# A change to a kernel

A Trainium2 kernel in raw Bass. Each change is traced through the code before it is run; then its result is given, and at the end why.

## The inputs

The reference program's inputs, by name, type and shape:

~~~text
L0_attn_x: float32 [16, 256, 128]
L0_attn_W_qkv: float32 [128, 384]
L0_attn_ln_gamma: float32 [8]
L0_attn_ln_beta: float32 [8]
L0_attn_W_proj: float32 [128, 128]
L0_attn_b_proj: float32 [128]
L0_ffn_Win: float32 [128, 64]
L0_ffn_bin_: float32 [64]
L0_ffn_W1: float32 [64, 16]
L0_ffn_b1: float32 [64, 16]
L0_ffn_W2: float32 [64, 16]
L0_ffn_b2: float32 [64]
L0_ffn_Wout: float32 [64, 128]
L0_ffn_bout: float32 [128]
L1_attn_Wq: float32 [128, 128]
L1_attn_bq: float32 [128]
L1_attn_Wk: float32 [128, 128]
L1_attn_bk: float32 [128]
L1_attn_Wv: float32 [128, 128]
L1_attn_bv: float32 [128]
L1_attn_Wo: float32 [128, 128]
L1_attn_bo: float32 [128]
L1_ffn_gamma: float32 [128]
L1_ffn_beta: float32 [128]
L1_ffn_w_q: float32 [2048, 128]
L1_ffn_keys: float32 [8, 32, 2, 128]
L1_ffn_key_in: float32 [1024, 128]
L1_ffn_key_out: float32 [1024, 128]
~~~

## The kernel

This version passes the check below. Parts that the changes do not touch are left out, as marked.

~~~python
import concourse.bass as bass
from concourse import mybir
from contextlib import ExitStack
import numpy as np
P = 128
D = 128
BATCH, SEQ = 16, 256
T = BATCH * SEQ
NT = T // P
HEADS, HD = 16, 8
WIN = 64
GT = 4
NG = NT // GT
GW = GT * P
NP_ = NT // 2
# ... lines 16 to 24 left out
SLOTS = 64
PAIRS = HEADS // 2
def build(nc, A, out):
# ... lines 28 to 30 left out
    X = mybir.AxisListType.X
    ctx = ExitStack()
    with ctx:
        def sb(name, shape):
            return ctx.enter_context(nc.sbuf_tensor(name, shape, fp32))
        def sem(name):
            return ctx.enter_context(nc.semaphore(name))
        def sems(stage, names):
            return {n: sem(f"{stage}_{n}") for n in names.split()}
        x_sb = sb("x_sb", [P, NT, D])
        xT = sb("xT", [P, T])
        ident = sb("ident", [P, P])
        hmask = sb("hmask", [P, HEADS])
# ... lines 44 to 51 left out
        xn = sb("xn", [P, 2, GT, D])
# ... lines 53 to 60 left out
        wout2 = sb("wout2", [P, D])
        w2o = sb("w2o", [P, JPE, D])
        bout_bc = sb("bout_bc", [P, D])
        ffn_add = sb("ffn_add", [P, D])
        wqkv = sb("wqkv", [P, 3 * D])
        wproj = sb("wproj", [P, D])
        bproj_bc = sb("bproj_bc", [P, D])
# ... lines 68 to 73 stand in the diff
        w1T = sb("w1T", [P, 4, D])
        bqc = sb("bqc", [P, 1])
        bkc = sb("bkc", [P, 1])
        bq_bc = sb("bq_bc", [P, D])
        upper = sb("upper", [P, P])
        slots = sb("slots", [P, SLOTS])
        bv_bc = sb("bv_bc", [P, D])
        bo_bc = sb("bo_bc", [P, D])
# ... lines 82 to 84 left out
        kout = sb("kout", [P, NCH, D])
# ... lines 86 to 89 left out
        def cut(at, *shape):
            n = int(np.prod(shape))
            v = work[:, at:at + n]
            if len(shape) == 2:
                v = v.rearrange("p (a b) -> p a b", b=shape[1])
            if len(shape) == 3:
                v = v.rearrange("p (a b c) -> p a b c", b=shape[1], c=shape[2])
            if len(shape) == 4:
                v = v.rearrange("p (a b c d) -> p a b c d", b=shape[1], c=shape[2], d=shape[3])
            return v, at + n
        bank = [ctx.enter_context(nc.psum_tensor(f"bank{i}", [P, 512], fp32)) for i in range(8)]
# ... lines 101 to 104 left out
        s_out = sem("s_out")
        s_go = sem("s_go")
        s_set = sem("s_set")
        s_setp = sem("s_setp")
        s_ps = sem("s_ps")
# ... lines 110 to 117 stand in the diff
        last_x = {0: (s_x, 16 * NG)}
        last_x[1] = (ff["x"], 2 + NG)
        last_x[2] = (L0["x"], NP_)
        last_x[3] = (ff["x"], 2 + 2 * NG)
        last_x[4] = (pk["x"], 1 + NT)
        last_x[5] = (L1["x"], 1 + NP_)
# ... lines 124 to 145 left out
        sq1, o = cut(0, 2, SEQ)
        n2, o = cut(o, 2, SEQ)
        n2w, o = cut(o, 2, SEQ)
        m8, o = cut(o, 2, 8)
        selT, o = cut(o, 2, SEQ)
        sel, o = cut(o, 2, 2, P)
        rk, o = cut(o, 2, BATCH * HEADS)
        ones, o = cut(o, P)
# ... lines 154 to 165 stand in the diff
        mx1, o = cut(o, PAIRS)
        rec1, o = cut(o, PAIRS, 2)
        assert o <= 26000, o
        NPAIR = NT // 2
        bnst, o = cut(0, 8, 6)
# ... lines 171 to 217 left out
        def _(sp):
# ... lines 219 to 265 left out
            ov = out.rearrange("b (c p) d -> p (b c) d", p=P)
# ... lines 267 to 288 left out
                    nc.gpsimd.tensor_copy(xs0[:, par, :], xT[:, bass.ds(u * SEQ, SEQ)]).then_inc(s["xs"], 1)
# ... lines 290 to 303 left out
                nc.gpsimd.tensor_copy(xs1, xT[:, 0:SEQ]).then_inc(s["xs"], 1)
                with pool.Fori(1, NP_) as b:
                    pool.wait_ge(s["qv"], b)
                    nc.gpsimd.tensor_copy(xs1, xT[:, bass.ds(b * SEQ, SEQ)]).then_inc(s["xs"], 1)
# ... lines 308 to 310 left out
                    nc.gpsimd.tensor_copy(xs5, xT[:, bass.ds(p * 2 * P, 2 * P)]).then_inc(s["xs"], 1)
# ... lines 312 to 341 left out
        def _(dve):
            dve.sem_inc(pk["x"], 1)
            dve.sem_inc(ff["x"], 2)
            dve.sem_inc(L0["sub"], 4)
            dve.sem_inc(L0["on"], 1)
            dve.sem_inc(L1["x"], 1)
            def setup_ffn():
                dve.wait_ge(s_wf, 16 * NWF)
                nc.vector.tensor_scalar(b1e[:, :], w1c[:, :], bin2[:, 0:1], None, ALU.mult).then_inc(s_set, 1)
                dve.wait_ge(s_set, 1)
                nc.vector.tensor_tensor(b1e[:, :], b1e[:, :], b1c[:, :], ALU.add).then_inc(s_set, 1)
                nc.vector.tensor_copy(b2r[:, :], b2c[:, 0:1].to_broadcast([M_FF, P])).then_inc(s_set, 1)
                for j in range(JPE):
                    nc.vector.tensor_scalar(w2o[:, j, :], wout2[:, :], w2c[:, j:j + 1], None,
                                            ALU.mult).then_inc(s_set, 1)
                dve.wait_ge(s_ps, 1)
                nc.vector.tensor_tensor(ffn_add[:, :], bank[0][:, 0:D], bout_bc[:, :], ALU.add).then_inc(s_set, 1)
                dve.wait_ge(s_set, SET_FFN - 1)
                nc.vector.tensor_scalar(ffn_add[:, :], ffn_add[:, :], 0.5, None, ALU.mult).then_inc(s_set, 1)
            def setup_rest():
# ... lines 362 to 368 stand in the diff
                nc.vector.tensor_copy(w1T[:, :, :].rearrange("p a b -> p (a b)"), bank[1][:, :]).then_inc(s_set, 1)
                nc.vector.tensor_copy(keysT, bank[2][:, :]).then_inc(s_set, 1)
                for half in range(2):
                    nc.vector.tensor_copy(kinT[:, :, :, 16 * half:16 * (half + 1)].rearrange("p j c i -> p i c j"),
                                          bank[3 + half][:, :].rearrange("p (i c j) -> p i c j", c=4, j=NCH)).then_inc(s_set, 1)
# ... lines 374 to 378 left out
            def statistics(first, count, s, updated):
                dve.wait_ge(s["x"], updated)
                dve.sem_inc(s_go, 1)
                for t in range(count):
                    nc.vector.bn_stats(stats[:, bass.ds(first + t, 1), :],
                                       x_sb[:, bass.ds(first + t, 1), :]).then_inc(pr["stat"], 1)
            def prep(k):
# ... lines 386 to 391 left out
                even, odd = stats[:, :, 1], stats[:, :, 4]
                nc.vector.tensor_tensor(negmean[:, :], even, odd, ALU.add).then_inc(s["aggr"], 1)
                nc.vector.tensor_tensor(mdiff[:, :], even, odd, ALU.subtract).then_inc(s["aggr"], 1)
# ... lines 395 to 407 left out
                def normalise(n, par):
                    dve.wait_ge(s["tr"], base + n + 1)
                    for t in range(GT):
                        c = n * GT + t
                        last = nc.vector.tensor_scalar(xn[:, par, t, :], x_sb[:, bass.ds(c, 1), :],
                                                       negmean[:, bass.ds(c, 1)], rstd[:, bass.ds(c, 1)],
                                                       ALU.add, ALU.mult)
                    last.then_inc(s["xn"], 1)
# ... lines 416 to 418 left out
            def ffn(s, f):
# ... lines 420 to 433 left out
                def update(g, par):
                    dve.wait_ge(s["o"], base + g + 3)
                    dve.wait_ge(s["cb"], base + g + 1)
                    xg = x_sb[:, bass.ds(g * GT, GT), :].rearrange("p a b -> p (a b)")
                    nc.vector.scalar_tensor_tensor(xg, bank[4 + par][:, :], 0.5, xg, ALU.mult,
                                                   ALU.add).then_inc(s["x"], 1)
                    statistics(g * GT, GT, s, base + g + 3)
# ... lines 441 to 449 left out
            def l0(s):
# ... lines 451 to 485 left out
                def less_max(u, t):
                    for hh in range(2):
                        at = 4 * u + 2 * t + hh
                        dve.wait_ge(s["st"], at + 1)
                        sv = bank[2 * t + hh][:, :].rearrange("p (h k) -> p h k", k=WIN)
                        nc.vector.tensor_reduce(mx0[:, 2 * t + hh, :], sv, X, ALU.max).then_inc(s["mx"], 1)
                    for hh in range(2):
                        at = 4 * u + 2 * t + hh
# ... lines 494 to 500 left out
                def normalise(u):
                    dve.wait_ge(s["pv"], 2 * u + 4)
                    ov = bank[7][:, 0:288].rearrange("p (t h e) -> p t h e", t=2, e=HD + 1)
# ... lines 504 to 511 left out
                def update(u):
                    dve.wait_ge(s["y"], u + 1)
                    xu = x_sb[:, bass.ds(2 * u, 2), :].rearrange("p a b -> p (a b)")
                    nc.vector.tensor_tensor(xu, bank[6][:, 0:2 * P], xu, ALU.add).then_inc(s["x"], 1)
                    statistics(2 * u, 2, s, u + 1)
# ... lines 517 to 552 left out
            def l1(s):
                for half in range(2):
                    dve.wait_ge(s["pn"], half + 1)
                    nc.vector.tensor_copy(n2[:, half, :], bank[2 + half][:, 0:SEQ]).then_inc(s["nc"], 1)
                rounds = -(-TOP_U // 8)
                for r in range(rounds):
                    for half in range(2):
                        src = n2 if r == 0 else n2w
                        dve.wait_ge(s["nc"], half + 1)
                        if r:
                            dve.wait_ge(s["mr"], 4 * r - 2 + half + 1)
                        nc.vector.max(m8[:, half, :], src[:, half, :]).then_inc(s["mr"], 1)
                    if r < rounds - 1:
                        for half in range(2):
                            dve.wait_ge(s["mr"], 4 * r + half + 1)
                            nc.vector.match_replace(n2w[:, half, :], m8[:, half, :], (n2 if r == 0 else n2w)[:, half, :],
                                                    -1.0).then_inc(s["mr"], 1)
                dve.wait_ge(s["mr"], 4 * (rounds - 1) + 2)
                rank = (TOP_U - 1) % 8
                for half in range(2):
                    nc.vector.tensor_scalar(selT[:, half, :], n2[:, half, :], m8[:, half, rank:rank + 1], None,
                                            ALU.is_ge).then_inc(s["selT"], 1)
                dve.wait_ge(s["str"], 1)
# ... lines 576 to 582 stand in the diff
                    nc.vector.tensor_tensor(rk[:, c, :], bank[c][:, 0:BATCH * HEADS],
                                            sel[:, c, :, :].rearrange("p a b -> p (a b)"), ALU.mult).then_inc(s["mr"], 1)
# ... lines 585 to 601 stand in the diff
                            slots[:, :].unsqueeze(1).to_broadcast([P, HEADS, SLOTS]),
                            rk[:, c, bass.ds(b * HEADS, HEADS)].unsqueeze(2).to_broadcast([P, HEADS, SLOTS]),
# ... lines 604 to 630 stand in the diff
                                            ALU.mult).then_inc(s["rec"], 1)
                    dve.wait_ge(s["rec"], 2 * b + 2)
                    nc.vector.tensor_tensor(O1[:, :, 0:2 * HD].rearrange("p g (r d) -> p g r d", r=2),
# ... lines 634 to 669 stand in the diff
                for g in range(NG):
                    last = nc.vector.bn_stats(bnst[:, g, :], xT[:, g * GW:(g + 1) * GW])
                last.then_inc(s["bst"], 1)
                dve.wait_ge(s["bst"], f + 1)
                nc.vector.bn_aggr(bnmv, bnst.rearrange("p a b -> p (a b)")).then_inc(s["bag"], 1)
                dve.wait_ge(s["bag"], f + 1)
                nc.vector.tensor_scalar(bnve, bnmv[:, 1:2], LN_EPS, None, ALU.add).then_inc(s["bve"], 1)
# ... lines 677 to 679 left out
                nc.vector.tensor_tensor(bna, pg[:, :], bnrs, ALU.mult).then_inc(s["bsc"], 1)
                dve.wait_ge(s["bsc"], 2 * f + 1)
                nc.vector.tensor_tensor(bnrs, bnmv[:, 0:1], bna, ALU.mult).then_inc(s["brs"], 1)
                dve.wait_ge(s["brs"], 2 * f + 2)
                nc.vector.tensor_tensor(bnb, pb_[:, :], bnrs, ALU.subtract).then_inc(s["bsc"], 1)
                def front(n, par):
                    dve.wait_ge(s["sim"], base + n + 1)
                    dve.sem_inc(s_go, 1)
# ... lines 688 to 735 left out
                def rows(n, par):
# ... lines 737 to 758 left out
                def update(m, par):
                    dve.wait_ge(s["y"], base + m + 1)
                    xm = x_sb[:, bass.ds(m, 1), :].rearrange("p a b -> p (a b)")
                    nc.vector.scalar_tensor_tensor(xm, bank[6 + par][:, 0:D], 0.5, xm, ALU.mult,
                                                   ALU.add).then_inc(s["x"], 1)
                    if f == 0:
                        statistics(m, 1, s, m + 2)
# ... lines 766 to 799 left out
        def _(act):
# ... lines 801 to 810 left out
            def ffn(s, f):
                base = f * NG
                with act.Fori(0, NG // 2) as i:
                    for par in range(2):
# ... lines 815 to 817 left out
                        for j in list(range(JPE, NJ)) + list(range(JPE)):
                            nc.scalar.activation(h_ff[:, par, j, :], bank[2 + par][:, :], ACT.Relu,
                                                 bias=b1e[:, j:j + 1], scale=w1c[:, j:j + 1]).then_inc(s["h"], 1)
            def l0(s):
# ... lines 822 to 827 left out
                def keys(u):
                    act.wait_ge(s["qT"], u + 1)
                    act.wait_ge(s["kM"], u)
                    nc.scalar.activation(kR0, bank[4][:, 2 * P:4 * P], ACT.Copy).then_inc(s["kT"], 1)
                def exponentials(u, t):
                    for hh in range(2):
                        act.wait_ge(s["sub"], 4 * u + 2 * t + hh + 5)
                        nc.scalar.activation(E0[:, t, hh, :], E0[:, t, hh, :], ACT.Exp).then_inc(s["ex"], 1)
                def evacuate(u, t):
                    for hh in range(2):
                        act.wait_ge(s["pt"], 4 * u + 2 * t + hh + 1)
                        act.wait_ge(s["pv"], 2 * u + t + 1)
                        at = 8 * t + 4 * hh
                        nc.scalar.activation(PT0[:, at:at + 4, :].rearrange("p a b -> p (a b)"),
                                             bank[5 + hh][:, :], ACT.Copy).then_inc(s["pe"], 1)
                def outputs(u):
                    act.wait_ge(s["ot"], u + 1)
                    nc.scalar.activation(oT0, bank[5][:, 0:2 * P], ACT.Copy).then_inc(s["oe"], 1)
                def pair(u, back=True, one=True, two=True):
# ... lines 847 to 856 left out
                    if one:
                        exponentials(u + 1, 0)
                for u in range(2):
                    squares(u)
                    roots(u)
                    keys(u)
                exponentials(0, 0)
                pair(0, back=False)
                with act.Fori(0, NP_ // 2 - 2) as i:
                    pair(2 * i + 1)
                    pair(2 * i + 2)
                pair(NP_ - 3)
                pair(NP_ - 2, two=False)
                pair(NP_ - 1, one=False, two=False)
                outputs(NP_ - 1)
            def l1(s):
                with act.Fori(0, NP_ // 2) as i:
                    for par in range(2):
                        act.wait_ge(s["pq"], 2 * i + par + 1)
# ... lines 876 to 914 stand in the diff
                nc.scalar.activation(bnsd, bnve, ACT.Sqrt).then_inc(s["bsd"], 1)
                def exponentials(n, par):
                    act.wait_ge(s["cz"], base + n + 1)
                    nc.scalar.activation(cz.rearrange("p h k -> p (h k)"), cz.rearrange("p h k -> p (h k)"),
                                         ACT.Exp).then_inc(s["ez"], 1)
                    act.wait_ge(s["sr"], 2 * (base + n) + 2)
                    act.sem_inc(s_go, 1)
                    both = rows5[:, par, 1:3, :].rearrange("p b (k h r) -> p b k h r", h=PH, r=2)
                    for h in range(PH):
                        last = nc.scalar.activation(both[:, :, :, h, :], both[:, :, :, h, :], ACT.Exp,
                                                    bias=negT[:, par, h:h + 1])
                    last.then_inc(s["E"], 1)
                def scale(n, par):
                    act.wait_ge(s["rz"], base + n + 1)
                    act.sem_inc(s_go, 1)
                    ones = rows5[:, par, 0:4:3, :].rearrange("p b (k h r) -> p b k h r", h=PH, r=2)
                    for h in range(PH):
                        last = nc.scalar.activation(ones[:, :, :, h, :], ones[:, :, :, h, :], ACT.Copy,
# ... lines 933 to 943 left out
                def turn(p, gpar, u, n):
                    gelu(p, gpar, u)
                    gelu(p, gpar, u + 1)
                    exponentials(n, u // 2)
                    scale(n, u // 2)
# ... lines 949 to 973 left out
        def _(pe):
# ... lines 975 to 1043 left out
            def l0(s):
                def project(u, par):
                    pe.wait_ge(s["xs"], u + 1)
                    if not (isinstance(u, int) and u == 0):
                        pe.wait_ge(s["qT"], u)
                        pe.wait_ge(s["kT"], u)
                    for t in range(2):
                        last = nc.tensor.matmul(bank[4][:, t * 2 * D:(t + 1) * 2 * D], xs0[:, par, t * P:(t + 1) * P],
                                                wqkv[:, 0:2 * D], start=True, stop=True)
                    last.then_inc(s["qk"], 1)
# ... lines 1054 to 1069 left out
                def scores(u, par, t):
# ... lines 1071 to 1074 left out
                    for half in range(2):
                        keys = slice(t * P + half * WIN, t * P + (half + 1) * WIN)
                        for hh in range(2):
                            r = slice(hh * 64, (hh + 1) * 64)
                            mm = nc.tensor.matmul(bank[2 * t + hh][half * WIN:(half + 1) * WIN, :],
# ... lines 1080 to 1082 left out
                def turn(u, t):
                    for hh in range(2):
                        pe.wait_ge(s["ex"], 4 * u + 2 * t + hh + 1)
                        pe.wait_ge(s["pe"], 4 * u + 2 * t + hh + 1)
                        if t == 1 and hh == 1 and not (isinstance(u, int) and u == 0):
                            pe.wait_ge(s["x"], u)
                        for j in range(4):
                            last = nc.tensor.transpose(bank[5 + hh][:, j * P:(j + 1) * P],
                                                       E0[:, t, hh, j * P:(j + 1) * P], ident[:, :])
                        last.then_inc(s["pt"], 1)
                def weigh(u, par, t):
# ... lines 1094 to 1096 left out
                    vb = Vb0.rearrange("p a (w c) r e -> p a w c (r e)", w=4)
# ... lines 1098 to 1110 left out
                def outputs(u, last=False):
                    pe.wait_ge(s["oe"], u + 1)
                    pe.wait_ge(s["cb"], NG)
                    pe.wait_ge(s["pe"], 4 * u + 6 if last else 4 * u + 8)
                    for t in range(2):
                        last = nc.tensor.matmul(bank[6][:, t * D:(t + 1) * D], oT0[:, t * P:(t + 1) * P],
                                                wproj[:, :], start=True, stop=True)
                    last.then_inc(s["y"], 1)
# ... lines 1119 to 1155 left out
            def l1(s):
                pe.wait_ge(s_set, SET_W1T)
                for half in range(2):
                    for b in range(8):
                        n = half * 8 + b
                        par = n % 2
                        if n >= 2:
                            pe.wait_ge(s["psq"], n - 1)
                        nc.tensor.matmul(bank[par][:, 0:SEQ], w1T[:, 0, :], xT[:, n * SEQ:(n + 1) * SEQ],
                                         start=True, stop=True).then_inc(s["pq"], 1)
                        if b >= 1:
                            pe.wait_ge(s["psq"], n)
                            nc.tensor.matmul(bank[2 + half][:, 0:SEQ], headsel[:, b - 1, :], sq1[:, 1 - par, :],
                                             start=(b == 1), stop=False).then_inc(s["sq_used"], 1)
                    pe.wait_ge(s["psq"], half * 8 + 8)
                    nc.tensor.matmul(bank[2 + half][:, 0:SEQ], headsel[:, 7, :], sq1[:, 1, :], start=False,
                                     stop=True).then_inc(s["sq_used"], 1)
                    pe.wait_ge(s["sq_used"], 2 + half * 8 + 8)
                    pe.sem_inc(s["pn"], 1)
                pe.wait_ge(s["selT"], 2)
                for c in range(2):
                    for half in range(2):
                        last = nc.tensor.transpose(bank[4][:, (2 * c + half) * P:(2 * c + half + 1) * P],
                                                   selT[:, half, c * P:(c + 1) * P], ident[:, :])
                last.then_inc(s["str"], 1)
                pe.wait_ge(s["sel"], 2)
                picked = sel.rearrange("p c a b -> p c (a b)")
                nc.tensor.matmul(bank[0][:, 0:BATCH * HEADS], upper[:, :], picked[:, 0, :], start=True, stop=True)
# ... lines 1184 to 1295 stand in the diff
                    pe.wait_ge(s["zt"], f * NPAIR + p + 1)
                    if not (f == 0 and isinstance(p, int) and p + par == 0):
                        pe.wait_ge(s["O"], 2 * (base + 2 * p + par))
                    pe.sem_inc(s_go, 1)
                    z = zT[:, par * P:(par + 1) * P]
                    nc.tensor.matmul(bank[0][:, :], z, weff[:, :], start=True, stop=True)
                    nc.tensor.matmul(bank[1][:, :], z, weffk[:, :], start=True, stop=True).then_inc(s["sim"], 1)
                def experts(p, u):
                    unit = 4 * (f * NPAIR + p) + u
                    pe.wait_ge(s["xs"], f * NPAIR + p + 1)
                    if not (f == 0 and isinstance(p, int) and p == 0 and u < 2):
                        pe.wait_ge(s["g"], unit - 1)
                    pe.sem_inc(s_go, 1)
# ... lines 1309 to 1328 left out
                def outputs(m, par):
                    if not (f == 0 and isinstance(m, int) and m < 2):
                        pe.wait_ge(s["x"], base + m)
                    pe.wait_ge(s["cg"], 2 * (base + m) + 2)
                    pe.sem_inc(s_go, 1)
                    for j in range(NCH):
                        last = nc.tensor.matmul(bank[6 + par][:, 0:D],
                                                cg[:, par, :].rearrange("p (t j) -> p j t", j=NCH)[:, j, :],
                                                kout[:, j, :], start=(j == 0), stop=(j == NCH - 1))
                    last.then_inc(s["y"], 1)
# ... lines 1339 to 1362 left out
            pe.sem_inc(L1["sq_used"], 2)
            pe.sem_inc(L0["pv"], 2)
# ... lines 1365 to 1407 left out
~~~

## The check

Each version is built for the chip and then run in the instruction-level simulator with its race detector on. The run must end, and the outputs must be finite and agree with the reference within bounds. A version can fail by a data race, a semaphore race, a deadlock, NaN or inf, wrong values, a read of memory that it has not written, or a refusal by the build. The simulator fills memory that was never written with NaN and refuses most reads of bytes that still belong to an earlier tile. The race detector takes semaphore waits and drains, with what follows from them, as order. Queue order serves between TensorE's matmuls and transposes, except in the row-tile case below; on another engine it does not order a compute instruction's write after an earlier compute instruction's read, whatever the distance. It also counts as data races, when nothing orders them, two engines on one PSUM bank and 32-partition quadrant, reads included; two matmuls from different row tiles of one tiling mode into one bank and quadrant; and two Pool instructions in which different Q7 cores both read or both write the same 16 partitions, the cores being counted from each operand's start partition. A wait on an engine's compute instruction covers its earlier compute instructions. Most reads of SBUF or PSUM bytes last written under another tensor's name are refused, padding included.

## Change 1, to the kernel above

~~~diff
--- before.py
+++ after.py
@@ -68,6 +68,7 @@
         gcol = sb("gcol", [P, 1])
         bcol = sb("bcol", [P, 1])
         hm8 = sb("hm8", [P, 8])
+        hm4 = sb("hm4", [P, 4])
         gk = sb("gk", [P, 8])
         bk = sb("bk", [P, 8])
         w1nat = sb("w1nat", [P, 4, D])
@@ -110,8 +111,8 @@
         pr = sems("pr", "stat aggr nm ve sd rstd xn tr ev sq")
         ff = sems("ff", "s h hs o cb x")
         L0 = sems("l0", "hm kM xs qk v cent sq rsum var sd rs qn qt qT kT st mx sub ex pt pe pv vb rec on ot oe y cb x")
-        L1 = sems("l1", "sq_used pq psq pn nc mr selT str sel rk rm xs S qv k Qn vb kT g QM sc mx ex sT sTe pt pe pv "
-                        "rec oz on sca oe y cb x")
+        L1 = sems("l1", "hm sq_used pq psq pn nc mr selT str sel rk rm xs S qv k Qn vb vz kT g QM sc mx ex sT sTa sTv pt "
+                        "pea pev pv oc bk rec oz on sca oe y cb x")
         pk = sems("pk", "bst bag bve bsd brs bsc xs zt sim m8 cand eq xm c8 fx xp gd nt sr cz ez z rz O E Os W T "
                         "tok o g cg y x dz")
         pk_dm = [sem("pk_dm0"), sem("pk_dm1")]
@@ -154,12 +155,13 @@
         xs1, o = cut(o, SEQ)
         S1, o = cut(o, 2, 2, HEADS * SLOTS)
         Qn, o = cut(o, 2, P)
-        QM1, o = cut(o, HEADS * SLOTS)
+        QM1, o = cut(o, 4 * SLOTS)
         kT1, o = cut(o, SEQ)
-        Vs1, o = cut(o, 4, HEADS, HD + 1)
+        Vs1, o = cut(o, 4, PAIRS, 32)
         E1, o = cut(o, PAIRS, SEQ)
         PT1, o = cut(o, PAIRS, 2, P)
-        ST1, o = cut(o, PAIRS, SEQ)
+        ST1, o = cut(o, 2, PAIRS, SEQ)
+        OT1, o = cut(o, 2 * P)
         OSTEP = 48
         O1, o = cut(o, PAIRS, OSTEP)
         oT1, o = cut(o, 2, P)
@@ -362,7 +364,10 @@
                 dve.wait_ge(s_w, 16 * NW)
                 nc.vector.tensor_reduce(hm8[:, :], hmask[:, :].rearrange("p (g j) -> p j g", j=8), X,
                                         ALU.add).then_inc(L0["hm"], 1)
+                nc.vector.tensor_reduce(hm4[:, :], hmask[:, :].rearrange("p (g j) -> p j g", j=4), X,
+                                        ALU.add).then_inc(L1["hm"], 1)
                 dve.wait_ge(L0["hm"], 1)
+                dve.wait_ge(L1["hm"], 1)
                 nc.vector.tensor_scalar(gk[:, :], hm8[:, :], gcol[:, 0:1], None, ALU.mult).then_inc(s_set, 1)
                 nc.vector.tensor_scalar(bk[:, :], hm8[:, :], bcol[:, 0:1], None, ALU.mult).then_inc(s_set, 1)
                 dve.wait_ge(s_ps, 2)
@@ -576,7 +581,11 @@
                 nc.vector.tensor_copy(sel.rearrange("p a b c -> p (a b c)"), bank[4][:, :]).then_inc(s["sel"], 1)
                 nc.vector.memset(ones, 1.0).then_inc(s["sel"], 1)
                 nc.vector.memset(O1, 0.0).then_inc(s["oz"], 1)
-                nc.vector.memset(Vs1[:, :, :, HD], 1.0).then_inc(s["vb"], 1)
+                nc.vector.memset(Vs1, 0.0).then_inc(s["vz"], 1)
+                dve.wait_ge(s["vz"], 1)
+                for r in range(2):
+                    last = nc.vector.memset(Vs1[:, :, :, r * (HD + 1) + HD], 1.0)
+                last.then_inc(s["vb"], 1)
                 dve.wait_ge(s["sel"], 2)
                 dve.wait_ge(s["rm"], 1)
                 for c in range(2):
@@ -585,17 +594,28 @@
                 dve.wait_ge(s["mr"], 4 * (rounds - 1) + 4)
                 for c in range(2):
                     nc.vector.tensor_scalar(rk[:, c, :], rk[:, c, :], -1.0, None, ALU.add).then_inc(s["rk"], 1)
+                def inside(b):
+                    return not isinstance(b, int) or 0 <= b < NP_
                 def project(b, par):
+                    if not inside(b):
+                        return
                     dve.wait_ge(s["qv"], b + 1)
                     qv = bank[7][:, :].rearrange("p (c j d) -> p c j d", c=2, j=2)
                     nc.vector.tensor_tensor(Qn, qv[:, :, 0, :], bq_bc[:, :].unsqueeze(1).to_broadcast([P, 2, D]),
                                             ALU.add).then_inc(s["Qn"], 1)
+                    if not (isinstance(b, int) and b < 2):
+                        dve.wait_ge(s["pv"], b - 1)
                     for c in range(2):
-                        last = nc.vector.tensor_tensor(Vs1[:, 2 * par + c, :, 0:HD],
-                                                       qv[:, c, 1, :].rearrange("p (h d) -> p h d", d=HD),
-                                                       bv_bc[:, :].rearrange("p (h d) -> p h d", d=HD), ALU.add)
+                        last = nc.vector.tensor_tensor(
+                            Vs1[:, 2 * par + c, :, 0:2 * (HD + 1)].rearrange("p g (r e) -> p g r e", r=2)[:, :, :, 0:HD],
+                            qv[:, c, 1, :].rearrange("p (g r d) -> p g r d", r=2, d=HD),
+                            bv_bc[:, :].rearrange("p (g r d) -> p g r d", r=2, d=HD), ALU.add)
                     last.then_inc(s["vb"], 1)
                 def one_hot(b, par):
+                    if not inside(b):
+                        return
+                    if not (isinstance(b, int) and b < 2):
+                        dve.wait_ge(s["sT"], 4 * b - 4)
                     for c in range(2):
                         last = nc.vector.tensor_tensor(
                             S1[:, par, c, :].rearrange("p (h s) -> p h s", s=SLOTS),
@@ -604,27 +624,39 @@
                             ALU.is_equal)
                     last.then_inc(s["S"], 1)
                 def gathered(b):
-                    for i in range(2):
-                        dve.wait_ge(s["g"], 2 * b + i + 1)
-                        nc.vector.scalar_tensor_tensor(
-                            QM1[:, 512 * i:512 * (i + 1)].rearrange("p (h s) -> p h s", s=SLOTS),
-                            bank[4 + i][:, :].rearrange("p (h s) -> p h s", s=SLOTS), HD ** -0.5,
-                            hmask[:, 8 * i:8 * i + 8].unsqueeze(2).to_broadcast([P, 8, SLOTS]),
-                            ALU.mult, ALU.mult).then_inc(s["QM"], 1)
-                def maxima(b):
-                    for i in range(4):
-                        dve.wait_ge(s["sc"], 4 * b + i + 1)
-                        nc.vector.tensor_reduce(mx1[:, 2 * i:2 * i + 2],
-                                                bank[i][:, :].rearrange("p (g k) -> p g k", k=SEQ), X,
-                                                ALU.max, negate=True).then_inc(s["mx"], 1)
-                def evacuate_slots(b):
-                    for i in range(4):
-                        dve.wait_ge(s["sT"], 4 * b + i + 1)
-                        nc.vector.tensor_copy(ST1[:, 2 * i:2 * i + 2, :].rearrange("p a b -> p (a b)"),
-                                              bank[4 + i % 2][:, :]).then_inc(s["sTe"], 1)
+                    if not inside(b):
+                        return
+                    dve.wait_ge(s["g"], b + 1)
+                    nc.vector.scalar_tensor_tensor(
+                        QM1.rearrange("p (j s) -> p j s", s=SLOTS),
+                        bank[1][:, 0:4 * SLOTS].rearrange("p (j s) -> p j s", s=SLOTS), HD ** -0.5,
+                        hm4[:, :].unsqueeze(2).to_broadcast([P, 4, SLOTS]),
+                        ALU.mult, ALU.mult).then_inc(s["QM"], 1)
+                def maximum(b, i):
+                    if not inside(b):
+                        return
+                    dve.wait_ge(s["sc"], 4 * b + i + 1)
+                    nc.vector.tensor_reduce(mx1[:, 2 * i:2 * i + 2],
+                                            bank[i][:, :].rearrange("p (g k) -> p g k", k=SEQ), X,
+                                            ALU.max, negate=True).then_inc(s["mx"], 1)
+                def slots_3(b, par):
+                    if not inside(b):
+                        return
+                    dve.wait_ge(s["sT"], 4 * b + 3)
+                    nc.vector.tensor_copy(ST1[:, par, 6:8, :].rearrange("p a b -> p (a b)"),
+                                          bank[5][:, :]).then_inc(s["sTv"], 1)
+                def evacuate(b, i):
+                    if not inside(b):
+                        return
+                    dve.wait_ge(s["pt"], 4 * b + 2 - i)
+                    nc.vector.tensor_copy(PT1[:, 2 * i:2 * i + 2, :, :].rearrange("p a b c -> p (a b c)"),
+                                          bank[4 + i][:, :]).then_inc(s["pev"], 1)
                 def normalise(b):
-                    dve.wait_ge(s["pv"], b + 1)
-                    ov = bank[6][:, 0:PAIRS * 18].rearrange("p (g r e) -> p g r e", g=PAIRS, e=HD + 1)
+                    if not inside(b):
+                        return
+                    dve.wait_ge(s["bk"], b + 1)
+                    ov = bank[6][:, 0:2 * P].rearrange("p (g e) -> p g e", e=32)[:, :, 0:2 * (HD + 1)].rearrange(
+                        "p g (r e) -> p g r e", r=2)
                     nc.vector.reciprocal(rec1, ov[:, :, :, HD]).then_inc(s["rec"], 1)
                     dve.wait_ge(s["rec"], 2 * b + 1)
                     nc.vector.tensor_tensor(rec1, rec1, vmask[:, :].unsqueeze(1).to_broadcast([P, PAIRS, 2]),
@@ -634,36 +666,36 @@
                                             ov[:, :, :, 0:HD], rec1.unsqueeze(3).to_broadcast([P, PAIRS, 2, HD]),
                                             ALU.mult).then_inc(s["on"], 1)
                 def update(b):
+                    if not inside(b):
+                        return
                     dve.wait_ge(s["y"], b + 1)
                     xu = x_sb[:, bass.ds(2 * b, 2), :].rearrange("p a b -> p (a b)")
-                    nc.vector.tensor_tensor(xu, bank[7][:, 0:2 * P], xu, ALU.add).then_inc(s["x"], 1)
+                    nc.vector.tensor_tensor(xu, bank[0][:, 0:2 * P], xu, ALU.add).then_inc(s["x"], 1)
                     statistics(2 * b, 2, s, b + 2)
-                def sequence(b, par, first=False, last=False, ahead=True):
-                    maxima(b)
-                    evacuate_slots(b)
-                    if not last:
-                        project(b + 1, 1 - par)
-                    if not first:
-                        update(b - 1)
-                    if not last:
-                        gathered(b + 1)
-                    normalise(b)
-                    if ahead:
-                        one_hot(b + 2, par)
+                def sequence(b, par):
+                    maximum(b, 1)
+                    maximum(b, 0)
+                    slots_3(b, par)
+                    normalise(b - 1)
+                    maximum(b, 3)
+                    maximum(b, 2)
+                    evacuate(b, 1)
+                    evacuate(b, 0)
+                    gathered(b + 1)
+                    one_hot(b + 2, par)
+                    update(b - 1)
+                    project(b + 2, par)
                 dve.wait_ge(s["rk"], 2)
                 dve.wait_ge(s["oz"], 1)
-                project(0, 0)
-                one_hot(0, 0)
-                one_hot(1, 1)
-                gathered(0)
-                sequence(0, 0, first=True)
+                dve.wait_ge(s["vb"], 1)
+                sequence(-2, 0)
+                sequence(-1, 1)
+                sequence(0, 0)
                 with dve.Fori(0, NP_ // 2 - 2) as i:
                     sequence(2 * i + 1, 1)
                     sequence(2 * i + 2, 0)
-                sequence(NP_ - 3, 1)
-                sequence(NP_ - 2, 0, ahead=False)
-                sequence(NP_ - 1, 1, last=True, ahead=False)
-                update(NP_ - 1)
+                for b in range(NP_ - 3, NP_ + 1):
+                    sequence(b, b % 2)
             def product_keys(s, f):
                 base = f * NT
                 dve.wait_ge(pr["ev"], 2 + (2 * f + 4) * NG)
@@ -876,39 +908,67 @@
                         act.wait_ge(s["sq_used"], 2 * i + par + 1)
                         nc.scalar.activation(sq1[:, par, :], bank[par][:, 0:SEQ], ACT.Square,
                                              bias=bqc[:, 0:1]).then_inc(s["psq"], 1)
+                def inside(b):
+                    return not isinstance(b, int) or 0 <= b < NP_
                 def keys(b):
+                    if not inside(b):
+                        return
                     act.wait_ge(s["k"], b + 1)
+                    if not (isinstance(b, int) and b < 2):
+                        act.wait_ge(s["bk"], b - 1)
                     nc.scalar.activation(kT1, bank[6][:, SEQ:2 * SEQ], ACT.Identity,
                                          bias=bkc[:, 0:1]).then_inc(s["kT"], 1)
-                def exponentials(b):
-                    for i in range(4):
-                        act.wait_ge(s["mx"], 4 * b + i + 1)
-                        for g in range(2 * i, 2 * i + 2):
-                            last = nc.scalar.activation(E1[:, g, :], bank[i][:, (g % 2) * SEQ:(g % 2 + 1) * SEQ],
-                                                        ACT.Exp, bias=mx1[:, g:g + 1])
-                        last.then_inc(s["ex"], 1)
-                def evacuate(b):
-                    for i in range(4):
-                        act.wait_ge(s["pt"], 4 * b + i + 1)
-                        nc.scalar.activation(PT1[:, 2 * i:2 * i + 2, :, :].rearrange("p a b c -> p (a b c)"),
-                                             bank[4 + i % 2][:, :], ACT.Copy).then_inc(s["pe"], 1)
+                def exponentials(b, i, order):
+                    if not inside(b):
+                        return
+                    act.wait_ge(s["mx"], 4 * b + order + 1)
+                    for g in range(2 * i, 2 * i + 2):
+                        last = nc.scalar.activation(E1[:, g, :], bank[i][:, (g % 2) * SEQ:(g % 2 + 1) * SEQ],
+                                                    ACT.Exp, bias=mx1[:, g:g + 1])
+                    last.then_inc(s["ex"], 1)
+                def slots(b, par, i, order):
+                    if not inside(b):
+                        return
+                    act.wait_ge(s["sT"], 4 * b + order + 1)
+                    nc.scalar.activation(ST1[:, par, 2 * i:2 * i + 2, :].rearrange("p a b -> p (a b)"),
+                                         bank[4 + i % 2][:, :], ACT.Copy).then_inc(s["sTa"], 1)
+                def evacuate(b, i, order):
+                    if not inside(b):
+                        return
+                    act.wait_ge(s["pt"], 4 * b + order + 1)
+                    nc.scalar.activation(PT1[:, 2 * i:2 * i + 2, :, :].rearrange("p a b c -> p (a b c)"),
+                                         bank[4 + i % 2][:, :], ACT.Copy).then_inc(s["pea"], 1)
+                def weighed(b):
+                    if not inside(b):
+                        return
+                    act.wait_ge(s["pv"], b + 1)
+                    nc.scalar.activation(OT1, bank[6][:, 0:2 * P], ACT.Copy).then_inc(s["oc"], 1)
                 def outputs(b):
+                    if not inside(b):
+                        return
                     act.wait_ge(s["sca"], b + 1)
                     nc.scalar.activation(oT1.rearrange("p a b -> p (a b)"), bank[7][:, 0:2 * P],
                                          ACT.Copy).then_inc(s["oe"], 1)
-                def sequence(b, first=False, last=False):
-                    exponentials(b)
-                    if not first:
-                        outputs(b - 1)
-                    if not last:
-                        keys(b + 1)
-                    evacuate(b)
-                keys(0)
-                sequence(0, first=True)
-                with act.Fori(1, NP_ - 1) as b:
-                    sequence(b)
-                sequence(NP_ - 1, last=True)
-                outputs(NP_ - 1)
+                def sequence(b, par):
+                    weighed(b - 1)
+                    slots(b, par, 0, 1)
+                    exponentials(b, 1, 0)
+                    slots(b, par, 2, 3)
+                    exponentials(b, 0, 1)
+                    exponentials(b, 3, 2)
+                    exponentials(b, 2, 3)
+                    keys(b + 1)
+                    outputs(b - 1)
+                    evacuate(b, 3, 2)
+                    evacuate(b, 2, 3)
+                    slots(b + 1, 1 - par, 1, 0)
+                sequence(-1, 1)
+                sequence(0, 0)
+                with act.Fori(0, NP_ // 2 - 2) as i:
+                    sequence(2 * i + 1, 1)
+                    sequence(2 * i + 2, 0)
+                for b in range(NP_ - 3, NP_ + 1):
+                    sequence(b, b % 2)
             def product_keys(s, f):
                 base = f * NT
                 act.wait_ge(s["bve"], f + 1)
@@ -1184,112 +1244,159 @@
                 nc.tensor.matmul(bank[1][:, 0:BATCH * HEADS], upper[:, :], picked[:, 1, :], start=True, stop=False)
                 nc.tensor.matmul(bank[1][:, 0:BATCH * HEADS], ones, picked[:, 0, :], start=False,
                                  stop=True).then_inc(s["rm"], 1)
+                def inside(b):
+                    return not isinstance(b, int) or 0 <= b < NP_
                 def project(b):
+                    if not inside(b):
+                        return
                     pe.wait_ge(s["xs"], b + 1)
-                    if not (isinstance(b, int) and b < 2):
-                        pe.wait_ge(s["oe"], b - 1)
+                    if not (isinstance(b, int) and b < 3):
+                        pe.wait_ge(s["oe"], b - 2)
+                    if not (isinstance(b, int) and b < 1):
+                        pe.wait_ge(s["kT"], b)
+                        pe.wait_ge(s["vb"], b + 1)
                     for c in range(2):
                         last = nc.tensor.matmul(bank[7][:, 2 * D * c:2 * D * (c + 1)], xs1[:, c * P:(c + 1) * P],
                                                 w1T[:, 0:3:2, :], start=True, stop=True)
                     last.then_inc(s["qv"], 1)
                     nc.tensor.matmul(bank[6][:, SEQ:2 * SEQ], w1T[:, 1, :], xT[:, bass.ds(b * SEQ, SEQ)], start=True,
                                      stop=True).then_inc(s["k"], 1)
-                def gather(b, par, first=False):
+                def gather(b, par):
+                    if not inside(b):
+                        return
                     pe.wait_ge(s["Qn"], b + 1)
                     pe.wait_ge(s["S"], b + 1)
-                    for i in range(2):
+                    if not (isinstance(b, int) and b < 1):
+                        pe.wait_ge(s["ex"], 4 * b - 3)
+                    for c in range(2):
+                        for g in range(4):
+                            last = nc.tensor.matmul(bank[1][32 * g:32 * (g + 1), 0:4 * SLOTS], Qn[:, c, 32 * g:32 * (g + 1)],
+                                                    S1[:, par, c, 4 * SLOTS * g:4 * SLOTS * (g + 1)], start=(c == 0),
+                                                    stop=(c == 1))
+                    last.then_inc(s["g"], 1)
+                def scores(b):
+                    if not inside(b):
+                        return
+                    pe.wait_ge(s["kT"], b + 1)
+                    pe.wait_ge(s["QM"], b + 1)
+                    if not (isinstance(b, int) and b < 2):
+                        pe.wait_ge(s["x"], b)
+                    pe.sem_inc(s_go, 1)
+                    for l in range(2):
+                        for g in range(4):
+                            r = slice(32 * g, 32 * (g + 1))
+                            mm = nc.tensor.matmul(bank[g][:, l * SEQ:(l + 1) * SEQ], QM1[r, l * P:(l + 1) * P], kT1[r, :],
+                                                  start=True, stop=True)
+                            if l:
+                                mm.then_inc(s["sc"], 1)
+                def turn_slots(b, par, i):
+                    if not inside(b):
+                        return
+                    first = isinstance(b, int) and b == 0
+                    if i == 0 and not first:
+                        pe.wait_ge(s["pea"], 2 * b)
+                    if i == 1:
+                        pe.wait_ge(s["S"], b + 1)
                         if not first:
-                            pe.wait_ge(s["pe"], 4 * b - 1 + i)
+                            pe.wait_ge(s["pea"], 2 * b - 1)
+                    if i == 2:
+                        pe.wait_ge(s["sTa"], 3 * b + 2)
+                    if i == 3:
+                        pe.wait_ge(s["sTa"], 3 * b + 1)
+                    for j in range(4):
+                        g, c = 2 * i + j // 2, j % 2
+                        last = nc.tensor.transpose(bank[4 + i % 2][:, j * P:(j + 1) * P],
+                                                   S1[:, par, c, g * P:(g + 1) * P], ident[:, :])
+                    last.then_inc(s["sT"], 1)
+                def turn(b, i, order):
+                    if not inside(b):
+                        return
+                    pe.wait_ge(s["ex"], 4 * b + order + 1)
+                    if i == 0:
+                        pe.wait_ge(s["sTa"], 3 * b + 3)
+                    if i == 1:
+                        pe.wait_ge(s["sTv"], b + 1)
+                    if i == 2:
+                        pe.wait_ge(s["pev"], 2 * b + 2)
+                    if i == 3:
+                        pe.wait_ge(s["pev"], 2 * b + 1)
+                    for j in range(4):
+                        g, c = 2 * i + j // 2, j % 2
+                        last = nc.tensor.transpose(bank[4 + i % 2][:, j * P:(j + 1) * P],
+                                                   E1[:, g, c * P:(c + 1) * P], ident[:, :])
+                    last.then_inc(s["pt"], 1)
+                def weigh(b, par):
+                    if not inside(b):
+                        return
+                    pe.wait_ge(s["pea"], 2 * b + 2)
+                    pe.wait_ge(s["pev"], 2 * b + 2)
+                    pe.wait_ge(s["vb"], b + 2)
+                    if not (isinstance(b, int) and b < 1):
+                        pe.wait_ge(s["on"], b)
+                    for half in range(2):
                         for c in range(2):
-                            last = nc.tensor.matmul(bank[4 + i][:, :], Qn[:, c, :],
-                                                    S1[:, par, c, 512 * i:512 * (i + 1)], start=(c == 0),
-                                                    stop=(c == 1))
-                        last.then_inc(s["g"], 1)
-                def scores(b):
-                    pe.wait_ge(s["kT"], b + 1)
-                    for i in range(4):
-                        if i % 2 == 0:
-                            pe.wait_ge(s["QM"], 2 * b + i // 2 + 1)
-                        for g in range(2 * i, 2 * i + 2):
-                            last = nc.tensor.matmul(bank[i][:, (g % 2) * SEQ:(g % 2 + 1) * SEQ],
-                                                    QM1[:, g * P:(g + 1) * P], kT1, start=True, stop=True)
-                        last.then_inc(s["sc"], 1)
-                def turn_slots(b, par):
-                    for i in range(4):
-                        if i >= 2:
-                            pe.wait_ge(s["sTe"], 4 * b + i - 1)
-                        for j in range(4):
-                            g, c = 2 * i + j // 2, j % 2
-                            last = nc.tensor.transpose(bank[4 + i % 2][:, j * P:(j + 1) * P],
-                                                       S1[:, par, c, g * P:(g + 1) * P], ident[:, :])
-                        last.then_inc(s["sT"], 1)
-                def turn(b):
-                    for i in range(4):
-                        pe.wait_ge(s["ex"], 4 * b + i + 1)
-                        if i < 2:
-                            pe.wait_ge(s["sTe"], 4 * b + i + 3)
-                        else:
-                            pe.wait_ge(s["pe"], 4 * b + i - 1)
-                        for j in range(4):
-                            g, c = 2 * i + j // 2, j % 2
-                            last = nc.tensor.transpose(bank[4 + i % 2][:, j * P:(j + 1) * P],
-                                                       E1[:, g, c * P:(c + 1) * P], ident[:, :])
-                        last.then_inc(s["pt"], 1)
-                def weigh(b, par, last=False):
-                    pe.wait_ge(s["pe"], 4 * b + 4)
-                    pe.wait_ge(s["vb"], b + 2)
-                    if last:
-                        pe.wait_ge(s["oe"], b)
-                    else:
-                        pe.wait_ge(s["kT"], b + 2)
-                    for g in range(PAIRS):
-                        for c in range(2):
-                            mm = nc.tensor.matmul(bank[6][:, g * 18:(g + 1) * 18], PT1[:, g, c, :],
-                                                  Vs1[:, 2 * par + c, 2 * g:2 * g + 2, :], start=(c == 0),
-                                                  stop=(c == 1))
-                    mm.then_inc(s["pv"], 1)
-                def scatter(b):
+                            for q in range(4):
+                                g = 4 * half + q
+                                last = nc.tensor.matmul(bank[6][32 * q:32 * (q + 1), half * P:(half + 1) * P],
+                                                        Vs1[:, 2 * par + c, g, :], PT1[:, g, c, :], start=(c == 0),
+                                                        stop=(c == 1))
+                    last.then_inc(s["pv"], 1)
+                def turn_back(b):
+                    if not inside(b):
+                        return
+                    pe.wait_ge(s["oc"], b + 1)
+                    for half in range(2):
+                        c = slice(half * P, (half + 1) * P)
+                        last = nc.tensor.transpose(bank[6][:, c], OT1[:, c], ident[:, :])
+                    last.then_inc(s["bk"], 1)
+                def scatter(b, par):
+                    if not inside(b):
+                        return
                     pe.wait_ge(s["on"], b + 1)
-                    pe.wait_ge(s["sTe"], 4 * b + 4)
-                    pe.wait_ge(s["x"], b + 1)
+                    pe.wait_ge(s["sTa"], 3 * b + 3)
+                    pe.wait_ge(s["sTv"], b + 1)
+                    pe.wait_ge(s["vb"], min(b + 4, NP_ + 1) if isinstance(b, int) else b + 4)
                     rows = O1.rearrange("p g k -> p (g k)")
                     for odd in range(2):
                         for c in range(4):
                             g = 2 * c + odd
                             at = OSTEP * g - 2 * HD * odd
-                            last = nc.tensor.matmul(bank[7][32 * c:32 * (c + 1), 0:SEQ], rows[:, at:at + 32], ST1[:, g, :],
-                                                    start=(odd == 0), stop=(odd == 1))
+                            last = nc.tensor.matmul(bank[7][32 * c:32 * (c + 1), 0:SEQ], rows[:, at:at + 32],
+                                                    ST1[:, par, g, :], start=(odd == 0), stop=(odd == 1))
                     last.then_inc(s["sca"], 1)
-                def outputs(b, valued):
+                def outputs(b):
+                    if not inside(b):
+                        return
                     pe.wait_ge(s["oe"], b + 1)
                     pe.wait_ge(s["cb"], NG)
-                    pe.wait_ge(s["vb"], valued)
                     for t in range(2):
-                        last = nc.tensor.matmul(bank[7][:, t * D:(t + 1) * D], oT1[:, t, :], w1T[:, 3, :],
+                        last = nc.tensor.matmul(bank[0][:, t * D:(t + 1) * D], oT1[:, t, :], w1T[:, 3, :],
                                                 start=True, stop=True)
                     last.then_inc(s["y"], 1)
-                def sequence(b, par, first=False, last=False):
+                def sequence(b, par):
+                    weigh(b - 1, 1 - par)
                     scores(b)
-                    if not first:
-                        scatter(b - 1)
-                    turn_slots(b, par)
-                    if not last:
-                        project(b + 1)
-                    turn(b)
-                    if not first:
-                        outputs(b - 1, b + 2 if last else b + 3)
-                    if not last:
-                        gather(b + 1, 1 - par)
-                    weigh(b, par, last)
-                project(0)
-                gather(0, 0, first=True)
-                sequence(0, 0, first=True)
-                with pe.Fori(0, NP_ // 2 - 1) as i:
+                    turn_slots(b, par, 0)
+                    turn_slots(b, par, 3)
+                    turn_slots(b, par, 2)
+                    turn_back(b - 1)
+                    gather(b + 1, 1 - par)
+                    turn(b, 1, 0)
+                    turn(b, 0, 1)
+                    scatter(b - 1, 1 - par)
+                    turn(b, 3, 2)
+                    turn(b, 2, 3)
+                    outputs(b - 1)
+                    project(b + 2)
+                    turn_slots(b + 1, 1 - par, 1)
+                sequence(-2, 0)
+                sequence(-1, 1)
+                sequence(0, 0)
+                with pe.Fori(0, NP_ // 2 - 2) as i:
                     sequence(2 * i + 1, 1)
                     sequence(2 * i + 2, 0)
-                sequence(NP_ - 1, 1, last=True)
-                scatter(NP_ - 1)
-                outputs(NP_ - 1, NP_ + 1)
+                for b in range(NP_ - 3, NP_ + 1):
+                    sequence(b, b % 2)
             def product_keys(s, f):
                 base = f * NT
                 def similarities(p, par):
~~~

### Trace

1. Hunks in order.
 - New SBUF `hm4` [P,4].
 - L1 semaphores: `sTe` becomes `sTa`/`sTv`, `pe` becomes `pea`/`pev`; `hm`, `vz`, `oc`, `bk` are new.
 - Work layout: `QM1` 256 columns, `Vs1` [4,8,32], `ST1` doubled, `OT1` new.
 - Setup: `hm4` reduce, `L1["hm"]`.
 - DVE: `Vs1` zeroed, then ones; `project`, `one_hot`, `gathered`, `maximum`, `slots_3`, `evacuate`, `normalise`, `update` reordered in `sequence`, b from -2 to 16.
 - ACT: `keys`, `exponentials`, `slots`, `evacuate`, `weighed`, `outputs`, b from -1.
 - PE: `gather` in bank 1 as column tiles, `scores` as row tiles, `weigh` transposed into bank 6, `turn_back`, `outputs` in bank 0.

2. Space and counts. The printed cuts sum to 3216 up to `ones`, then 256+4096+256+256+256+1024+2048+2048+4096+256+384+256+8+16 = 18472 of 26000. L1 holds 42 semaphores; the printed groups give about 133 beside the singles, below the 256 on the core, of which some are reserved.

3. Arithmetic of `gather` and `scores`. `hm4[p,j]` sums `hmask[p,4g+j]`, which assumes that `hmask` marks 8-row heads; its fill is not printed, but HEADS=16, HD=8 fit. Bank 1 rows 32g.. receive columns `256g:256(g+1)` of S1, heads 4g..4g+3; the mask keeps the row's own head. Scores for l, g use rows 32g.. and columns l*128, heads 4g+2l and +1, so bank g holds pairs 2g and 2g+1, as `E1[:, g]` expects. In gather, c=0 starts one group per quadrant and c=1 adds; the Trainium skill's PSUM page makes the cleared region bank × quadrant, so the four groups do not disturb each other.

4. Row tiles. Do two row tiles meet in a bank? Row tile g writes only bank g, both l. Other tilings of banks 0 and 1 are separated: `gather(b+1)` waits `ex` 4b+1, the exp of bank 1; `scores(b+1)` waits `QM` b+2. `outputs(b-1)` in bank 0 follows `turn(b,0,1)`, which waited `ex` 4b+2; `scores(b+1)` waits `x` ≥ b+1, and with the initial 1 that is update(b-1). Starts at partition 96 are legal tile positions in the skill's TensorE page.

5. Order numbers. `sT`: PE issues i = 1,0,3,2 giving 4b+1..4b+4; ACT slots orders 0,1,3 and DVE `4 * b + 3` match. `sc` increments in g order; DVE waits 4b+2 first for bank 1. `mx`, `ex`, `pt` run 1,0,3,2 and match `order`; DVE evacuate waits `4 * b + 2 - i`: 4b+1 for i=1, 4b+2 for i=0.

6. Banks 4 and 5. Bank 4: slots0 waits `pea` 2b (turn 2 of b-1); slots2 waits `sTa` 3b+2; turn0 waits `sTa` 3b+3; turn2 waits `pev` 2b+2. Bank 5: slots1 waits `pea` 2b-1; slots3 waits `sTa` 3b+1; turn1 waits `sTv` b+1; turn3 waits `pev` 2b+1. Each names exactly the previous tenant's reader.

7. Bank 6 has three engines. PE: weigh(b-1), turn_back(b-1), then the k half of project(b+2). ACT keys(b+1) waits `bk` ≥ b, so it follows turn_back(b-1); project(b+2) waits `kT` b+2. weigh(b-1) waits `pea` 2b, and that evacuation follows keys(b) on ACT; it also waits `on` b-1. turn_back waits `oc`. Do DVE normalise(b-1) and ACT keys(b+1), both released by `bk` ≥ b, read one bank together? keys follows `exponentials(b, 3, 2)`, which waited `mx` 4b+3; `maximum(b, 3)` is issued after `normalise(b - 1)`, and a wait covers earlier instructions. They are ordered. At b=0 no normalise exists; at b=16 no keys.

8. Bank 7. project(b+2) waits `oe` ≥ b, `vb` ≥ b+3, so both former readers are done. scatter(b) waits `vb` b+4, the read of project(b+2); at the end min gives 17 = 1+16. ACT outputs(b-1) starts after `sca`, behind that DVE read.

9. Banks 0 to 3 against the next scores: keys(b+1) follows all exp(b) on ACT, and gathered(b+1) follows all maxima on DVE; the `kT` and `QM` waits cover both. Last trip: outputs(15) overwrites what update(14) read; normalise(15) follows update(14), and `on` 16 gates scatter(15), earlier on PE.

10. SBUF reuse.
 - `Qn` is single: DVE project(b+2) waits `qv` b+3, behind gather(b+1).
 - `QM1`: gathered(b+1) waits `g` b+2, behind scores(b).
 - `kT1`: keys(b+1) follows exp(b,3), whose maximum waited `sc` 4b+4.
 - `Vs1`: project(b+2) waits `pv` b+1, weigh(b).
 - `S1`: one_hot(b+2) waits `sT` 4b+4.
 - `E1`: the first exp waits mx, then sc, behind turn(b-1).
 - `PT1`: pt of b lies behind weigh(b-1).
 - `ST1`: slots(b+1,1) waits sT behind scatter(b-1).
 - `O1`: bk b+1 lies behind scatter(b-1). `OT1`: pv behind turn_back(b-1). `oT1`: sca behind outputs(b-1).
 - `rec1`: the reciprocal after an earlier read on DVE is ordered by `on` b, weigh(b), `bk`.

11. New bytes. `Vs1` is fully zeroed, `vz` awaited, ones at columns 8 and 17, `vb` 1 awaited before project writes 0..7 and 9..16; columns 18..31 remain zero. weigh then fills all 128 rows of bank 6 columns 0..255, `OT1` takes all, and the two transposes give column half*128+32q+e, hence 32g+e as normalise reads.

12. Deadlock, first trips. PE seq(-2): project(0). DVE seq(-2): one_hot(0), project(0). ACT seq(-1): keys(0), slots(0,1). PE seq(-1): gather(0), project(1) on `kT` 1 and `vb` 2, turn_slots(0,1). DVE seq(-1): gathered(0), one_hot(1), project(1). PE seq(0): scores(0) and onward. DVE project(2) in seq(0) waits `pv` 1, weigh(0) at the head of PE seq(1), which needs `pea` 2, `pev` 2, `vb` 2 and `on` at most 0, all available; nothing left in PE seq(0) needs project(2).

13. Middle trip. PE needs Qn(b+1) from DVE seq(b-1); scatter(b-1) needs `vb` b+3, DVE project(b+1), which needed only weigh(b-1). normalise(b-1) needs turn_back(b-1), which needs ACT slots0 and weighed, both ahead of the first exp. ACT slots(b,2,3) needs turn_slots(b,2), gated only by ACT's slots0. ACT outputs(b-1) needs scatter, before turn 3. No cycle. The loops cover 1..12, then 13..16, with parities b%2; Pool supplies xs up to 15.

14. Other references to removed names in unprinted lines are not shown. Every printed buffer reuse is closed. The riskiest access is bank 6 shared by keys and normalise, closed by `act.wait_ge(s["mx"], 4 * b + order + 1)` with `maximum(b, 3)` placed after `normalise(b - 1)`. The forecast is a pass, with small doubt about unprinted lines.

Verdict before the run: it passes the check (chance of passing: 83 in 100).

### Result

The version passed the check. It also gave the right result on a Trainium2 chip.

## Why change 1 passed

A near version failed with a data race:

~~~text
PsumBankConflict: PSUM bank conflict (core 0): PE WRITE(bank7) and the earlier DVE READ(bank7) both use PSUM bank 7, partitions 0-31, and nothing orders them: the earlier instruction is DVE instruction #2375 and engine PE is only synchronized with DVE instructions through #2373.
Prior Instruction I-3256 : DVE TensorTensor out=[dt.float32@work_set+8592:[[26000, 128], [32, 8], [9, 2], [1, 8]]] in=[dt.float32@bank7_set+384:[[512, 128], [1, 128]], dt.float32@bv_bc_set:[[128, 128], [1, 128]]] op=AluOpType.add  update:S[l1_vb]++1
[cut]
~~~

From that version to this one:

~~~diff
--- before.py
+++ after.py
@@ -1255,4 +1255,5 @@
                     if not (isinstance(b, int) and b < 1):
                         pe.wait_ge(s["kT"], b)
+                        pe.wait_ge(s["vb"], b + 1)
                     for c in range(2):
                         last = nc.tensor.matmul(bank[7][:, 2 * D * c:2 * D * (c + 1)], xs1[:, c * P:(c + 1) * P],
~~~

The easiest place to break is bank 7 at start-up. PE `project(b)` overwrites it, while DVE `project(b-1)` reads it three times: the `Qn` add, then two `Vs1` adds, the last of which raises `vb`. The count starts at 1 from the ones memset, so that read is complete at `vb` b+1, which is what `pe.wait_ge(s["vb"], b + 1)` asks.

In steady state other waits give the same order: `project(b+2)` follows `scatter(b-1)`, which waited `vb` b+3. At b=1 there is no scatter. PE has then passed only `gather(0)`'s `Qn` 1, and `kT` 1 says nothing about the DVE reads.

The near version lacks exactly this wait. Its message names the last DVE read: output `work_set+8592` is `Vs1` start 8336 plus 256, so par 0, c=1; input `bank7_set+384` is c=1, j=1. PE is synchronised through #2373, likely the `Qn` add, and the reader is #2375. The pair is therefore likely DVE `project(0)` and PE `project(1)`.

The deciding rule is that two engines on one bank and quadrant must be ordered. The check and message state it, and the Trainium skill's PSUM page calls such overlap a hardware error. The near version on a chip: not run. This version also gave the right result on a chip.

The trace in hindsight. The forecast was right. Step 8 decided it with "vb ≥ b+3" for `project(b+2)`, and step 12 put the critical trip at "`kT` 1 and `vb` 2". It did not say that only the start-up trip depends on this line, and step 14 ranked bank 6 as riskier.

Step 2 is false in "about 133 beside the singles": the printed groups give 10+6+30+42+35, plus two `pk_dm`, 125. Step 13 is false in "which needed only weigh(b-1)": DVE `project(b+1)` also waits `qv` b+2. That is raised by PE at the end of the preceding sequence, so no cycle follows.

Step 3 assumed the unprinted `hmask` fill, and step 14 left references in unprinted lines open; the passing run settles both for this kernel.

To carry over. When a software pipeline is deepened and a PSUM bank is refilled ahead, check the first trips separately: a wait inherited from a later stage such as `scatter` is absent there, and a wait on a reader's first instruction does not cover its later reads.
